# A change to a kernel

A Trainium2 kernel in Tile for eight cores. Each change is traced through the code before it is run; then its result is given, and at the end why.

## The inputs

From the reference program:

~~~python
kernel_name = 'mk_prb_d1_jaxref_r8_b21353'
~~~

The reference program's inputs, by name, type and shape, before any split over the cores:

~~~text
L0_attn_x: bfloat16 [1, 1024, 256]
L0_attn_Wqkv: bfloat16 [256, 768]
L0_attn_Wproj: bfloat16 [256, 256]
L0_attn_lambda_q1: bfloat16 [8]
L0_attn_lambda_k1: bfloat16 [8]
L0_attn_lambda_q2: bfloat16 [8]
L0_attn_lambda_k2: bfloat16 [8]
L0_ffn_w_gating: bfloat16 [2, 256, 1024]
L0_ffn_w_linear: bfloat16 [1024, 256]
~~~

## The kernel

This version passes the check below.

~~~python
import math
import concourse.bass as bass
from concourse import mybir
BF = mybir.dt.bfloat16
F32 = mybir.dt.float32
U16 = mybir.dt.uint16
U32 = mybir.dt.uint32
ACT = mybir.ActivationFunctionType
OP = mybir.AluOpType
AX = mybir.AxisListType
LAMBDA_INIT = 0.8 - 0.6 * math.exp(-0.3 * (2 - 1))
EPS = 1e-5
ALL8 = ("core_a", "core_b", "hbm")
C_GELU = math.sqrt(2.0 / math.pi)
TMIN = 2.0 ** -6
SC = 1.0 / math.sqrt(8.0)
KR = 1.0 / (1.0 - LAMBDA_INIT) ** 2
def max_guarded(nc, tc, cp, wp, pp, every_x, wqkv_sb, wproj_sb, every_y, nlam, nhalf, ident, out):
    V = nc.vector
    G = nc.gpsimd
    dnf = cp.tile([128, 8, 256], BF, name="dnf")
    w_h = cp.tile([128, 2, 2, 8], BF, name="w_h")
    wv_h = cp.tile([128, 2, 16], BF, name="wv_h")
    qk_h = cp.tile([8, 2, 1024], BF, name="qk_h")
    v_h = cp.tile([128, 8, 16], BF, name="v_h")
    a_t = cp.tile([128, 8, 16], F32, name="a_t")
    a_h = cp.tile([128, 2, 8, 16], F32, name="a_h")
    df = cp.tile([128, 8, 16], F32, name="dfg")
    sq = cp.tile([128, 8, 16], F32, name="sqg")
    ss = cp.tile([128, 8], F32, name="ssg")
    rr = cp.tile([128, 8], F32, name="rrg")
    dn_h = cp.tile([128, 8, 16], BF, name="dn_h")
    dn_i = cp.tile([128, 256], BF, name="dn_i")
    fo_i = cp.tile([128, 256], F32, name="fo_i")
    pfa = cp.tile([128, 8, 256], F32, name="pfa")
    foa = cp.tile([128, 8, 256], BF, name="foa")
    with tc.For_i(0, 16, 1) as h:
        for c in range(2):
            G.tensor_copy(out=wv_h[:, c, :], in_=wqkv_sb[:, c, bass.ds(h * 16 + 512, 16)])
        pv = pp.tile([128, 8, 16], F32, name="pv", tag="A", bufs=1)
        for r in range(8):
            for c in range(2):
                nc.tensor.matmul(pv[:, r, :], lhsT=every_x[:, r, c, :], rhs=wv_h[:, c, :], start=(c == 0), stop=(c == 1))
        V.tensor_copy(out=v_h[:], in_=pv[:])
        with tc.For_i(0, 2, 1) as t:
            for c in range(2):
                for k in range(2):
                    G.tensor_copy(out=w_h[:, c, k, :], in_=wqkv_sb[:, c, bass.ds(h * 8 + t * 256 + k * 128, 8)])
            for k in range(2):
                ps = pp.tile([8, 1024], F32, name="ps", tag="S", bufs=3)
                for n in range(2):
                    for c in range(2):
                        nc.tensor.matmul(ps[:, n * 512:(n + 1) * 512], lhsT=w_h[:, c, k, :], rhs=every_x[:, 4 * n:4 * n + 4, c, :],
                                         start=(c == 0), stop=(c == 1))
                V.tensor_copy(out=qk_h[:, k, :], in_=ps[:])
            for i in range(8):
                w = (i + 1) * 128
                ps = pp.tile([128, 1024], F32, name="ps", tag="S", bufs=3)
                for c0 in range(0, w, 512):
                    c1 = min(w, c0 + 512)
                    nc.tensor.matmul(ps[:, c0:c1], lhsT=qk_h[:, 0, i * 128:w], rhs=qk_h[:, 1, c0:c1], start=True, stop=True)
                sc = wp.tile([128, 1024], F32, name="sc", tag="sc", bufs=2)
                nc.scalar.copy(out=sc[:, 0:w], in_=ps[:, 0:w])
                G.affine_select(out=sc[:, i * 128:w], in_=sc[:, i * 128:w], compare_op=OP.is_ge, fill=-3.0e38,
                                base=0, pattern=[[-1, 128]], channel_multiplier=1)
                mx = wp.tile([128, 1], F32, name="mx", tag="mx", bufs=2)
                V.tensor_reduce(out=mx[:], in_=sc[:, 0:w], axis=AX.X, op=OP.max)
                nm = wp.tile([128, 1], F32, name="nm", tag="nm", bufs=2)
                V.tensor_scalar(out=nm[:], in0=mx[:], scalar1=-SC, scalar2=None, op0=OP.mult)
                pe = wp.tile([128, 1024], BF, name="pe", tag="pe", bufs=2)
                nc.scalar.activation(out=pe[:, 0:w], in_=sc[:, 0:w], func=ACT.Exp, scale=SC, bias=nm[:])
                den = wp.tile([128, 1], F32, name="den", tag="den", bufs=2)
                V.reduce_sum(out=den[:], in_=pe[:, 0:w], axis=AX.X)
                V.reciprocal(out=den[:], in_=den[:])
                pt = pp.tile([128, 8, 128], BF, name="ptg", tag="B", bufs=1)
                for j in range(i + 1):
                    nc.tensor.transpose(out=pt[:, j, :], in_=pe[:, j * 128:(j + 1) * 128], identity=ident[:])
                ptg = wp.tile([128, 8, 128], BF, name="pts", tag="pts", bufs=2)
                V.tensor_copy(out=ptg[:, 0:i + 1, :], in_=pt[:, 0:i + 1, :])
                ao = pp.tile([128, 16], F32, name="ao", tag="A", bufs=1)
                for j in range(i + 1):
                    nc.tensor.matmul(ao[:], lhsT=ptg[:, j, :], rhs=v_h[:, j, :], start=(j == 0), stop=(j == i))
                V.tensor_scalar(out=a_t[:, i, :], in0=ao[:], scalar1=den[:], scalar2=None, op0=OP.mult)
            G.tensor_copy(out=a_h[:, bass.ds(t, 1), :, :], in_=a_t[:].unsqueeze(1))
        V.scalar_tensor_tensor(out=df[:], in0=a_h[:, 1], scalar=nlam[:], in1=a_h[:, 0], op0=OP.mult, op1=OP.add)
        V.tensor_tensor(out=sq[:], in0=df[:], in1=df[:], op=OP.mult)
        V.reduce_sum(out=ss[:], in_=sq[:], axis=AX.X)
        V.tensor_scalar(out=ss[:], in0=ss[:], scalar1=KR / 16.0, scalar2=KR * EPS, op0=OP.mult, op1=OP.add)
        G.tensor_tensor(out=rr[:], in0=ss[:], in1=nhalf[:, 0:8], op=OP.pow)
        V.tensor_tensor(out=dn_h[:], in0=df[:], in1=rr[:].unsqueeze(2).to_broadcast([128, 8, 16]), op=OP.mult)
        G.tensor_copy(out=dnf[:, :, bass.ds(h * 16, 16)], in_=dn_h[:])
    with tc.For_i(0, 8, 1) as i:
        G.tensor_copy(out=dn_i[:].unsqueeze(1), in_=dnf[:, bass.ds(i, 1), :])
        pd = pp.tile([128, 2, 128], BF, name="pdg", tag="B", bufs=1)
        for c in range(2):
            nc.tensor.transpose(out=pd[:, c, :], in_=dn_i[:, c * 128:(c + 1) * 128], identity=ident[:])
        dT = wp.tile([128, 2, 128], BF, name="dTg", tag="dTg", bufs=2)
        V.tensor_copy(out=dT[:], in_=pd[:])
        pf = pp.tile([128, 256], F32, name="pfg", tag="A", bufs=1)
        for c in range(2):
            nc.tensor.matmul(pf[:], lhsT=dT[:, c, :], rhs=wproj_sb[:, c, :], start=(c == 0), stop=(c == 1))
        V.tensor_copy(out=fo_i[:], in_=pf[:])
        G.tensor_copy(out=pfa[:, bass.ds(i, 1), :], in_=fo_i[:].unsqueeze(1))
    V.tensor_tensor(out=foa[:], in0=pfa[:], in1=every_y[:], op=OP.add)
    nc.sync.dma_start(out=out[0].rearrange("(n p) f -> p n f", p=128), in_=foa[:])
def input_shard_spec():
    return {
        "L0_attn_x": (None, ALL8, None),
        "L0_ffn_w_gating": (None, None, ALL8),
        "L0_ffn_w_linear": (ALL8, None),
    }
def kernel(tc, ins, outs):
    nc = tc.nc
    x = ins["L0_attn_x"]
    wqkv = ins["L0_attn_Wqkv"]
    wproj = ins["L0_attn_Wproj"]
    wg = ins["L0_ffn_w_gating"]
    wl = ins["L0_ffn_w_linear"]
    out = outs[0]
    with (
        tc.sbuf_pool(name="cst", bufs=1) as cp,
        tc.sbuf_pool(name="wrk", bufs=3) as wp,
        tc.psum_pool(name="ps", bufs=2) as pp,
    ):
        V = nc.vector
        G = nc.gpsimd
        x_sb = cp.tile([128, 256], BF, name="x_sb")
        nc.sync.dma_start(out=x_sb[:], in_=x[0])
        wqkv_sb = cp.tile([128, 2, 768], BF, name="wqkv_sb")
        wqkv_v = wqkv.rearrange("(t p) f -> p t f", p=128)
        nc.scalar.dma_start(out=wqkv_sb[:, :, 0:512], in_=wqkv_v[:, :, 0:512])
        nc.sync.dma_start(out=wqkv_sb[:, :, 512:768], in_=wqkv_v[:, :, 512:768])
        wcat = cp.tile([128, 768], BF, name="wcat")
        nc.sync.dma_start(
            out=wcat[:, 0:512].rearrange("p (g t f) -> p g t f", g=2, t=2),
            in_=wg.rearrange("g (t p) f -> p g t f", p=128),
        )
        nc.sync.dma_start(out=wcat[:, 512:768], in_=wl[:, :])
        lam_sb = cp.tile([128, 4, 8], BF, name="lam_sb")
        for i, nm in enumerate(["L0_attn_lambda_q1", "L0_attn_lambda_q2", "L0_attn_lambda_k1", "L0_attn_lambda_k2"]):
            nc.sync.dma_start(out=lam_sb[:, i, :], in_=ins[nm][:].partition_broadcast(128))
        wproj_sb = cp.tile([128, 2, 256], BF, name="wproj_sb")
        nc.sync.dma_start(out=wproj_sb[:], in_=wproj.rearrange("(t p) f -> p t f", p=128))
        ident = cp.tile([128, 128], BF, name="ident")
        G.memset(ident[:], 0.0)
        G.affine_select(out=ident[:], in_=ident[:], compare_op=OP.not_equal, fill=1.0,
                        base=0, pattern=[[-1, 128]], channel_multiplier=1)
        nhalf = cp.tile([128, 16], F32, name="nhalf")
        G.memset(nhalf[:], -0.5)
        v_sb = cp.tile([128, 8, 2, 17], BF, name="v_sb")
        V.memset(v_sb[:], 1.0)
        epsln = cp.tile([128, 1], F32, name="epsln")
        V.memset(epsln[:], EPS)
        epsr = cp.tile([128, 1], F32, name="epsr")
        V.memset(epsr[:], KR * EPS)
        qkT = cp.tile([128, 2, 1024], BF, name="qkT")
        wga = cp.tile([128, 8, 256], BF, name="wga")
        wua = cp.tile([128, 8, 256], BF, name="wua")
        wda = cp.tile([128, 8, 256], BF, name="wda")
        every_y = cp.tile([128, 8, 256], BF, name="every_y")
        every_x = cp.tile([128, 8, 2, 128], BF, name="every_x")
        recs = cp.tile([128, 32], F32, name="recs")
        ones = cp.tile([128, 1], BF, name="ones")
        V.memset(ones[:], 1.0)
        bad = cp.tile([1, 1], mybir.dt.int32, name="bad")
        oks = cp.tile([1, 8, 32], F32, name="oks")
        groups = [[0, 1, 2, 3], [4, 5, 6], [7]]
        steps = [2, 4, 4, 4, 4, 4, 4, 4, 4, 2]
        dall = [cp.tile([128, len(g) * 2, 128], BF, name=f"dall{i}") for i, g in enumerate(groups)]
        with (
            tc.collective(
                replica_groups=[list(range(8))],
                shared_outs=[qkT[:], v_sb[:], every_x[:], wga[:], wua[:], wda[:], every_y[:]] + [oks[:]] + [d[:] for d in dall],
                sems=8 + len(groups),
            ) as cc,
            tc.manual_schedule(),
        ):
            sqk, sv, sy, sg, su_, sdn, sok, sx = cc.sems[0:8]
            sd = cc.sems[8:]
            st = cp.tile([128, 6], F32, name="st")
            V.bn_stats(out=st[:], in_=x_sb[:])
            mv = cp.tile([128, 2], F32, name="mv")
            V.bn_aggr(out=mv[:], in_=st[:])
            std = cp.tile([128, 1], F32, name="std")
            nc.scalar.activation(out=std[:], in_=mv[:, 1:2], func=ACT.Sqrt, bias=epsln[:])
            warm = cp.tile([128, 1], F32, name="warm")
            nc.scalar.activation(out=warm[:], in_=epsln[:], func=ACT.Exp)
            rstd = cp.tile([128, 1], F32, name="rstd")
            V.reciprocal(out=rstd[:], in_=std[:])
            xnb = cp.tile([128, 256], BF, name="xnb")
            V.tensor_scalar(out=xnb[:], in0=x_sb[:], scalar1=mv[:, 0:1], scalar2=rstd[:],
                            op0=OP.subtract, op1=OP.mult)
            pt = pp.tile([128, 2, 128], BF, name="pt", tag="B", bufs=1)
            for t in range(2):
                nc.tensor.transpose(out=pt[:, t, :], in_=xnb[:, t * 128:(t + 1) * 128], identity=ident[:])
            xnT = cp.tile([128, 2, 128], BF, name="xnT")
            V.tensor_copy(out=xnT[:], in_=pt[:])
            qks = cp.tile([128, 4, 128], BF, name="qks")
            pqs = []
            for t in range(2):
                pq = pp.tile([128, 2, 128], F32, name="pq", tag="S", bufs=3)
                for k in range(2):
                    for c in range(2):
                        f0 = (2 * t + k) * 128
                        nc.tensor.matmul(pq[:, k, :], lhsT=wqkv_sb[:, c, f0:f0 + 128], rhs=xnT[:, c, :],
                                         start=(c == 0), stop=(c == 1))
                pqs.append(pq)
            pvv = pp.tile([128, 256], F32, name="pvv", tag="S", bufs=3)
            for c in range(2):
                nc.tensor.matmul(pvv[:], lhsT=xnT[:, c, :], rhs=wqkv_sb[:, c, 512:768], start=(c == 0), stop=(c == 1))
            vs = cp.tile([128, 256], BF, name="vs")
            nc.scalar.copy(out=qks[:, 0:2, :], in_=pqs[0][:])
            nc.scalar.copy(out=vs[:], in_=pvv[:])
            wqe = cp.tile([128, 768], U16, name="wqe")
            wqm = cp.tile([128, 768], BF, name="wqm")
            wqs = cp.tile([128, 768], BF, name="wqs")
            wq8 = cp.tile([128, 768], BF, name="wq8")
            V.tensor_scalar(out=wqe[:], in0=wcat[:].bitcast(U16), scalar1=0x7F80, scalar2=None, op0=OP.bitwise_and)
            V.tensor_scalar(out=wqm[:], in0=wqe[:].bitcast(BF), scalar1=TMIN, scalar2=24.0, op0=OP.max, op1=OP.mult)
            V.tensor_tensor(out=wqs[:], in0=wcat[:], in1=wqm[:], op=OP.add)
            V.tensor_copy(out=qks[:, 2:4, :], in_=pqs[1][:])
            V.tensor_tensor(out=wq8[:], in0=wqs[:], in1=wqm[:], op=OP.subtract)
            for t in range(2):
                for h in range(2):
                    m = 2 * t + h
                    cc.remote_dma_broadcast_einops(qkT[32 * m:32 * m + 8], qks[64 * h:64 * h + 64, 2 * t:2 * t + 2, :],
                                                   remote_sem=sqk, rearrange="R (S d) k b -> S d k (R b)")
            cc.remote_dma_broadcast_einops(v_sb[:, :, :, 0:16], vs[:].rearrange("p (h s d) -> p h s d", h=2, s=8),
                                           remote_sem=sv, rearrange="R p h S d -> S p R h d")
            for q, (wt, sem) in enumerate(((wga, sg), (wua, su_), (wda, sdn))):
                cc.remote_dma_broadcast_einops(wt[:], wq8[:, q * 256:(q + 1) * 256], remote_sem=sem, repeat="R p f -> S p R f")
            cc.remote_dma_broadcast_einops(every_x[:], xnT[:], remote_sem=sx, repeat="R p k f -> S p R k f")
            xn = cp.tile([128, 256], F32, name="xn")
            xe = cp.tile([128, 256], U32, name="xe")
            xm = cp.tile([128, 256], F32, name="xm")
            xs = cp.tile([128, 256], BF, name="xs")
            xq = cp.tile([128, 256], BF, name="xq")
            lp = cp.tile([128, 2, 8], F32, name="lp")
            ls = cp.tile([128, 2], F32, name="ls")
            le = cp.tile([128, 2], F32, name="le")
            nlam = cp.tile([128, 1], F32, name="nlam")
            V.tensor_tensor(out=lp[:], in0=lam_sb[:, 0:2, :], in1=lam_sb[:, 2:4, :], op=OP.mult)
            V.tensor_scalar(out=xn[:], in0=x_sb[:], scalar1=mv[:, 0:1], scalar2=rstd[:],
                            op0=OP.subtract, op1=OP.mult)
            V.reduce_sum(out=ls[:], in_=lp[:], axis=AX.X)
            nc.scalar.activation(out=le[:], in_=ls[:], func=ACT.Exp)
            V.tensor_scalar(out=xe[:], in0=xn[:].bitcast(U32), scalar1=0x7F800000, scalar2=None, op0=OP.bitwise_and)
            V.tensor_tensor(out=nlam[:], in0=le[:, 1:2], in1=le[:, 0:1], op=OP.subtract)
            V.tensor_scalar(out=xm[:], in0=xe[:].bitcast(F32), scalar1=TMIN, scalar2=24.0, op0=OP.max, op1=OP.mult)
            V.tensor_scalar(out=nlam[:], in0=nlam[:], scalar1=-LAMBDA_INIT, scalar2=None, op0=OP.add)
            V.tensor_tensor(out=xs[:], in0=xn[:], in1=xm[:], op=OP.add)
            V.tensor_tensor(out=xq[:], in0=xs[:], in1=xm[:], op=OP.subtract)
            xqT = cp.tile([128, 2, 128], BF, name="xqT")
            cc.wait_inc(sqk, 64, acquire=[qkT[:]])
            blocks = [(i, j) for i in range(8) for j in [i] + list(range(i))]
            cuts = [0]
            for n in steps:
                cuts.append(cuts[-1] + n)
            assert cuts[-1] == len(blocks)
            acc_t = {}
            first = {}
            prs = {}
            def acc_slot(i):
                key = 1 if i == 7 else 0
                if key not in acc_t:
                    acc_t[key] = pp.tile([128, 4 if key else 28, 17], F32, name=f"acc{key}", tag="A", bufs=1)
                return key, (0 if key else i * 4)
            def scores(k):
                blk = blocks[cuts[k]:cuts[k + 1]]
                sus = [pp.tile([128, 2, 4, 128], F32, name="su", tag="S", bufs=3) for _ in range(2)]
                for bi, (i, j) in enumerate(blk):
                    for p in range(2):
                        for h in range(2):
                            r = 32 * (2 * p + h)
                            nc.tensor.matmul(sus[p][:, h, bi, :], lhsT=qkT[r:r + 8, 1, j * 128:(j + 1) * 128],
                                             rhs=qkT[r:r + 8, 0, i * 128:(i + 1) * 128], start=True, stop=True)
                prs[k] = []
                for p in range(2):
                    nb = len(blk)
                    pr = wp.tile([128, 2, 4, 128], BF, name="pr", tag="pr", bufs=6)
                    nc.scalar.activation(out=pr[:, :, 0:nb, :], in_=sus[p][:, :, 0:nb, :], func=ACT.Exp, scale=SC)
                    for bi, (i, j) in enumerate(blk):
                        if i == j:
                            G.affine_select(out=pr[:, :, bi, :], in_=pr[:, :, bi, :], compare_op=OP.is_ge,
                                            fill=0.0, base=0, pattern=[[0, 2], [1, 128]], channel_multiplier=-1)
                    prs[k].append(pr)
            def values(k, p, tiles=range(8)):
                blk = blocks[cuts[k]:cuts[k + 1]]
                for bi, (i, j) in enumerate(blk):
                    if i not in tiles:
                        continue
                    key, m0 = acc_slot(i)
                    for h in range(2):
                        nc.tensor.matmul(acc_t[key][:, m0 + 2 * p + h, :], lhsT=prs[k][p][:, h, bi, :], rhs=v_sb[:, j, h, :],
                                         start=(key not in first), stop=(j == max(i - 1, 0)), skip_group_check=True)
                        first[key] = True
            def run(*lists):
                lists = [list(x) for x in lists]
                while any(lists):
                    for x in lists:
                        if x:
                            x.pop(0)()
            def norm_ops(gi, tail):
                g = groups[gi]
                n = len(g)
                key, m0 = acc_slot(g[0])
                a = acc_t[key][:, m0:m0 + 4 * n, :]
                rec = recs[:, g[0] * 4:(g[-1] + 1) * 4]
                A = wp.tile([128, n * 4, 16], F32, name="A", tag="A", bufs=2)
                Av = A[:].rearrange("p (n t h) d -> p n t (h d)", n=n, t=2)
                df = wp.tile([128, n * 2, 16], F32, name="df", tag="df", bufs=2)
                sq = wp.tile([128, n * 2, 16], F32, name="sq", tag="sq", bufs=2)
                ss = wp.tile([128, n * 2], F32, name="ss", tag="ss", bufs=2)
                rr = wp.tile([128, n * 2], F32, name="rr", tag="rr", bufs=2)
                rq = wp.tile([128, n * 2], F32, name="rq", tag="rq", bufs=2)
                drr[gi] = (df, rr)
                ops = [
                    lambda: V.reciprocal(out=rec, in_=a[:, :, 16]),
                    lambda: V.tensor_tensor(out=A[:], in0=a[:, :, 0:16],
                                            in1=rec.unsqueeze(2).to_broadcast([128, n * 4, 16]), op=OP.mult),
                    lambda: V.scalar_tensor_tensor(out=df[:].rearrange("p (n h) d -> p n (h d)", n=n), in0=Av[:, :, 1, :],
                                                   scalar=nlam[:], in1=Av[:, :, 0, :], op0=OP.mult, op1=OP.add),
                    lambda: V.tensor_tensor(out=sq[:], in0=df[:], in1=df[:], op=OP.mult),
                    lambda: V.reduce_sum(out=ss[:], in_=sq[:], axis=AX.X),
                ]
                if tail:
                    ops += [
                        lambda: nc.scalar.activation(out=rq[:], in_=ss[:], func=ACT.Sqrt, scale=KR / 16.0, bias=epsr[:]),
                        lambda: V.reciprocal(out=rr[:], in_=rq[:]),
                    ]
                else:
                    def rs():
                        V.tensor_scalar(out=ss[:], in0=ss[:], scalar1=KR / 16.0, scalar2=KR * EPS, op0=OP.mult, op1=OP.add)
                        G.tensor_tensor(out=rr[:], in0=ss[:], in1=nhalf[:, 0:n * 2], op=OP.pow)
                    ops.append(rs)
                return ops
            drr = {}
            def send(gi, tag="B"):
                df, rr = drr[gi]
                n = len(groups[gi])
                dn = wp.tile([128, n * 32], BF, name="dn", tag=f"dn{gi}", bufs=1)
                dT = wp.tile([n * 32, 128], BF, name="dT", tag=f"dT{gi}", bufs=1)
                pd = pp.tile([n * 32, 128], BF, name="pd", tag=tag, bufs=3 if tag == "S" else 1)
                def fin():
                    V.tensor_copy(out=dT[:], in_=pd[:])
                    cc.remote_dma_broadcast_einops(dall[gi][:], dT[:], remote_sem=sd[gi],
                                                   repeat="R (m d) b -> S (R d) m b", sizes={"d": 16})
                return [
                    lambda: V.tensor_tensor(out=dn[:].rearrange("p (m d) -> p m d", d=16), in0=df[:],
                                            in1=rr[:].unsqueeze(2).to_broadcast([128, n * 2, 16]), op=OP.mult),
                    lambda: nc.tensor.transpose(out=pd[:], in_=dn[:], identity=ident[:]),
                    fin,
                ]
            gu = cp.tile([128, 2, 8, 128], BF, name="gu")
            act = cp.tile([128, 1024], BF, name="act")
            actq = cp.tile([128, 1024], BF, name="actq")
            s1 = cp.tile([128, 1024], BF, name="s1")
            s2 = cp.tile([128, 1024], BF, name="s2")
            th = cp.tile([128, 1024], F32, name="th")
            ge = cp.tile([128, 1024], BF, name="ge")
            ae = cp.tile([128, 1024], U16, name="ae")
            am = cp.tile([128, 1024], BF, name="am")
            asm = cp.tile([128, 1024], BF, name="asm")
            gg = gu[:, 0].rearrange("p a b -> p (a b)")
            uu = gu[:, 1].rearrange("p a b -> p (a b)")
            def ffn_up(g, f):
                pg = pp.tile([128, 4, 128], F32, name="pg", tag="B", bufs=1)
                for hh in range(4):
                    for t in range(2):
                        nc.tensor.matmul(pg[:, hh, :],
                                         lhsT=(wua if g else wga)[:, 4 * f + hh, t * 128:(t + 1) * 128],
                                         rhs=xqT[:, t, :], start=(t == 0), stop=(t == 1))
                dst = gu[:, g, 4 * f:4 * f + 4, :]
                if g == 0:
                    V.tensor_copy(out=dst, in_=pg[:])
                else:
                    V.tensor_scalar(out=dst, in0=pg[:], scalar1=0.5, scalar2=None, op0=OP.mult)
            def gelu_a(f):
                sl = slice(f * 512, (f + 1) * 512)
                return [
                    lambda: V.tensor_tensor(out=s1[:, sl], in0=gg[:, sl], in1=gg[:, sl], op=OP.mult),
                    lambda: V.tensor_scalar(out=s1[:, sl], in0=s1[:, sl], scalar1=0.044715, scalar2=1.0, op0=OP.mult, op1=OP.add),
                    lambda: V.tensor_tensor(out=s2[:, sl], in0=s1[:, sl], in1=gg[:, sl], op=OP.mult),
                    lambda: nc.scalar.activation(out=th[:, sl], in_=s2[:, sl], func=ACT.Tanh, scale=C_GELU),
                ]
            def gelu_b(f):
                sl = slice(f * 512, (f + 1) * 512)
                return [
                    lambda: V.scalar_tensor_tensor(out=ge[:, sl], in0=th[:, sl], scalar=1.0, in1=gg[:, sl], op0=OP.add, op1=OP.mult),
                    lambda: V.tensor_tensor(out=act[:, sl], in0=ge[:, sl], in1=uu[:, sl], op=OP.mult),
                    lambda: V.tensor_scalar(out=ae[:, sl], in0=act[:, sl].bitcast(U16), scalar1=0x7F80, scalar2=None, op0=OP.bitwise_and),
                    lambda: V.tensor_scalar(out=am[:, sl], in0=ae[:, sl].bitcast(BF), scalar1=TMIN, scalar2=24.0, op0=OP.max, op1=OP.mult),
                    lambda: V.tensor_tensor(out=asm[:, sl], in0=act[:, sl], in1=am[:, sl], op=OP.add),
                    lambda: V.tensor_tensor(out=actq[:, sl], in0=asm[:, sl], in1=am[:, sl], op=OP.subtract),
                ]
            pos = []
            def ffn_down(f):
                if f == 0:
                    pos.append(pp.tile([128, 256], F32, name="po", tag="B", bufs=1))
                po = pos[0]
                for k in range(4 * f, 4 * f + 4):
                    nc.tensor.matmul(po[:], lhsT=actq[:, k * 128:(k + 1) * 128], rhs=wda[:, k, :],
                                     start=(k == 0), stop=(k == 7))
            def ffn_fin(filler):
                po = pos[0]
                ff = cp.tile([128, 256], BF, name="ff")
                V.tensor_copy(out=ff[:], in_=po[:])
                filler()
                yy = cp.tile([128, 256], BF, name="yy")
                V.tensor_tensor(out=yy[:], in0=ff[:], in1=x_sb[:], op=OP.add)
                cc.remote_dma_broadcast_einops(every_y[:], yy[:], remote_sem=sy, repeat="R p f -> S p R f")
            fos = [cp.tile([128, len(g), 256], BF, name=f"fo{gi}") for gi, g in enumerate(groups)]
            pfs = {}
            def project(gi):
                n = len(groups[gi])
                pfs[gi] = pp.tile([128, n, 256], F32, name="pf", tag="S", bufs=3)
                for ii in range(n):
                    for h in range(2):
                        nc.tensor.matmul(pfs[gi][:, ii, :], lhsT=dall[gi][:, 2 * ii + h, :], rhs=wproj_sb[:, h, :],
                                         start=(h == 0), stop=(h == 1))
            def finish(gi):
                g = groups[gi]
                V.tensor_tensor(out=fos[gi][:], in0=pfs[gi][:], in1=every_y[:, g[0]:g[-1] + 1, :], op=OP.add)
            def store(gi, eng):
                g = groups[gi]
                eng.dma_start(out=out[0, g[0] * 128:(g[-1] + 1) * 128, :].rearrange("(n p) f -> p n f", p=128), in_=fos[gi][:])
            def vals(k, tiles=range(8)):
                values(k, 0, tiles)
                values(k, 1, tiles)
            def vals(k, tiles=range(8)):
                values(k, 0, tiles)
                values(k, 1, tiles)
            scores(0)
            scores(1)
            pt2 = pp.tile([128, 2, 128], BF, name="pt2", tag="B", bufs=1)
            for t in range(2):
                nc.tensor.transpose(out=pt2[:, t, :], in_=xq[:, t * 128:(t + 1) * 128], identity=ident[:])
            V.tensor_copy(out=xqT[:], in_=pt2[:])
            scores(2)
            cc.wait_inc(sg, 16, acquire=[wga[:]])
            ffn_up(0, 0)
            cc.wait_inc(sv, 16, acquire=[v_sb[:]])
            vals(0)
            g0 = gelu_a(0)
            run(g0[:3])
            scores(3)
            g0[3]()
            vals(1)
            ffn_up(0, 1)
            g1 = gelu_a(1)
            scores(4)
            vals(2)
            n0 = norm_ops(0, False)
            run(n0[:2], g1[:2])
            cc.wait_inc(su_, 16, acquire=[wua[:]])
            b0 = gelu_b(0)
            run(g1[2:3], n0[2:3])
            ffn_up(1, 0)
            scores(5)
            g1[3]()
            vals(3)
            run(n0[3:], b0[:2])
            ffn_up(1, 1)
            scores(6)
            vals(4)
            b1 = gelu_b(1)
            run(b0[2:], b1[:2])
            cc.wait_inc(sdn, 16, acquire=[wda[:]])
            scores(7)
            vals(5)
            t0 = send(0)
            t0[0]()
            scores(8)
            t0[1]()
            vals(6)
            run(b1[2:4])
            t0[2]()
            run(b1[4:])
            ffn_down(0)
            vals(7, range(7))
            scores(9)
            n1 = norm_ops(1, False)
            run(n1[:3])
            ffn_down(1)
            vals(7, [7])
            vals(8)
            values(9, 0)
            values(9, 1)
            cc.wait_inc(sd[0], 16, acquire=[dall[0][:]])
            project(0)
            ffn_fin(n1[3])
            n2 = norm_ops(2, True)
            run(n2[:4], n1[4:])
            run(n2[4:])
            t2 = send(2, "B")
            t1 = send(1, "S")
            t2[0]()
            t1[0]()
            t2[1]()
            t1[1]()
            t2[2]()
            t1[2]()
            okc = cp.tile([128, 32], F32, name="okc")
            okq = cp.tile([128, 32], BF, name="okq")
            V.tensor_scalar(out=okc[:], in0=recs[:], scalar1=1e-30, scalar2=1e30, op0=OP.max, op1=OP.min)
            V.tensor_tensor(out=okq[:], in0=okc[:], in1=recs[:], op=OP.is_equal)
            pk = pp.tile([1, 32], F32, name="pk", tag="B", bufs=1)
            nc.tensor.matmul(pk[:], lhsT=ones[:], rhs=okq[:], start=True, stop=True)
            okn = cp.tile([1, 32], F32, name="okn")
            V.tensor_copy(out=okn[:], in_=pk[:])
            cc.remote_dma_broadcast_einops(oks[:], okn[:], remote_sem=sok, repeat="R p b -> S p R b")
            cc.wait_inc(sy, 16, acquire=[every_y[:]])
            finish(0)
            store(0, nc.sync)
            cc.wait_inc(sd[1], 16, acquire=[dall[1][:]])
            project(1)
            finish(1)
            store(1, nc.sync)
            cc.wait_inc(sd[2], 16, acquire=[dall[2][:]])
            project(2)
            finish(2)
            store(2, nc.scalar)
            cc.wait_inc(sx, 16, acquire=[every_x[:]])
            cc.wait_inc(sok, 16, acquire=[oks[:]])
            okt = cp.tile([1, 1], F32, name="okt")
            V.reduce_sum(out=okt[:], in_=oks[:].rearrange("p a b -> p (a b)"), axis=AX.X)
            V.tensor_scalar(out=bad[:], in0=okt[:], scalar1=-1.0, scalar2=32768.0, op0=OP.mult, op1=OP.add)
        nbad = nc.values_load(bad[0:1, 0:1], min_val=0, max_val=32768, skip_runtime_bounds_check_because="a count of flags")
        with tc.If(nbad > 0, preferred_fallthrough_block=False):
            max_guarded(nc, tc, cp, wp, pp, every_x, wqkv_sb, wproj_sb, every_y, nlam, nhalf, ident, out)
~~~

## The check

Each version is built for the chip and then run in the instruction-level simulator with its race detector on. The run must end, and the outputs must be finite and agree with the reference within bounds. A version can fail by a data race, a semaphore race, a deadlock, NaN or inf, wrong values, a read of memory that it has not written, or a refusal by the build. The simulator fills memory that was never written with NaN and refuses most reads of bytes that still belong to an earlier tile. Tile gives a tile its slot at its first write; tiles of one tag take their slots in the order in which the code first writes them, while other ready work may be reordered; a deadlock over slots is found when the kernel is built. The race detector takes semaphore waits and drains, with what follows from them, as order. Queue order serves between TensorE's matmuls and transposes, except in the row-tile case below; on another engine it does not order a compute instruction's write after an earlier compute instruction's read, whatever the distance. It also counts as data races, when nothing orders them, two engines on one PSUM bank and 32-partition quadrant, reads included; two matmuls from different row tiles of one tiling mode into one bank and quadrant; and two Pool instructions in which different Q7 cores both read or both write the same 16 partitions, the cores being counted from each operand's start partition. A wait on an engine's compute instruction covers its earlier compute instructions. Most reads of SBUF or PSUM bytes last written under another tensor's name are refused, padding included.

## Change 1, to the kernel above

~~~diff
--- before.py
+++ after.py
@@ -164,7 +164,7 @@
         V.memset(ones[:], 1.0)
         bad = cp.tile([1, 1], mybir.dt.int32, name="bad")
         oks = cp.tile([1, 8, 32], F32, name="oks")
-        groups = [[0, 1, 2, 3], [4, 5, 6], [7]]
+        groups = [[0, 1, 2, 3], [4, 5], [6, 7]]
         steps = [2, 4, 4, 4, 4, 4, 4, 4, 4, 2]
         dall = [cp.tile([128, len(g) * 2, 128], BF, name=f"dall{i}") for i, g in enumerate(groups)]
         with (
@@ -261,10 +261,10 @@
             first = {}
             prs = {}
             def acc_slot(i):
-                key = 1 if i == 7 else 0
+                key = 1 if i >= 6 else 0
                 if key not in acc_t:
-                    acc_t[key] = pp.tile([128, 4 if key else 28, 17], F32, name=f"acc{key}", tag="A", bufs=1)
-                return key, (0 if key else i * 4)
+                    acc_t[key] = pp.tile([128, 8 if key else 24, 17], F32, name=f"acc{key}", tag="A", bufs=1)
+                return key, (i - 6 if key else i) * 4
             def scores(k):
                 blk = blocks[cuts[k]:cuts[k + 1]]
                 sus = [pp.tile([128, 2, 4, 128], F32, name="su", tag="S", bufs=3) for _ in range(2)]
@@ -345,8 +345,9 @@
                     V.tensor_copy(out=dT[:], in_=pd[:])
                     cc.remote_dma_broadcast_einops(dall[gi][:], dT[:], remote_sem=sd[gi],
                                                    repeat="R (m d) b -> S (R d) m b", sizes={"d": 16})
+                eng = V if gi == 2 else G
                 return [
-                    lambda: V.tensor_tensor(out=dn[:].rearrange("p (m d) -> p m d", d=16), in0=df[:],
+                    lambda: eng.tensor_tensor(out=dn[:].rearrange("p (m d) -> p m d", d=16), in0=df[:],
                                             in1=rr[:].unsqueeze(2).to_broadcast([128, n * 2, 16]), op=OP.mult),
                     lambda: nc.tensor.transpose(out=pd[:], in_=dn[:], identity=ident[:]),
                     fin,
@@ -378,7 +379,7 @@
             def gelu_a(f):
                 sl = slice(f * 512, (f + 1) * 512)
                 return [
-                    lambda: V.tensor_tensor(out=s1[:, sl], in0=gg[:, sl], in1=gg[:, sl], op=OP.mult),
+                    lambda: G.tensor_tensor(out=s1[:, sl], in0=gg[:, sl], in1=gg[:, sl], op=OP.mult),
                     lambda: V.tensor_scalar(out=s1[:, sl], in0=s1[:, sl], scalar1=0.044715, scalar2=1.0, op0=OP.mult, op1=OP.add),
                     lambda: V.tensor_tensor(out=s2[:, sl], in0=s1[:, sl], in1=gg[:, sl], op=OP.mult),
                     lambda: nc.scalar.activation(out=th[:, sl], in_=s2[:, sl], func=ACT.Tanh, scale=C_GELU),
@@ -415,11 +416,16 @@
                 n = len(groups[gi])
                 pfs[gi] = pp.tile([128, n, 256], F32, name="pf", tag="S", bufs=3)
                 for ii in range(n):
+                    if gi == 2 and ii == 1:
+                        V.tensor_tensor(out=fos[gi][:, 0, :], in0=pfs[gi][:, 0, :], in1=every_y[:, 6, :], op=OP.add)
                     for h in range(2):
                         nc.tensor.matmul(pfs[gi][:, ii, :], lhsT=dall[gi][:, 2 * ii + h, :], rhs=wproj_sb[:, h, :],
                                          start=(h == 0), stop=(h == 1))
             def finish(gi):
                 g = groups[gi]
+                if gi == 2:
+                    V.tensor_tensor(out=fos[gi][:, 1, :], in0=pfs[gi][:, 1, :], in1=every_y[:, 7, :], op=OP.add)
+                    return
                 V.tensor_tensor(out=fos[gi][:], in0=pfs[gi][:], in1=every_y[:, g[0]:g[-1] + 1, :], op=OP.add)
             def store(gi, eng):
                 g = groups[gi]
@@ -466,40 +472,38 @@
             b1 = gelu_b(1)
             run(b0[2:], b1[:2])
             cc.wait_inc(sdn, 16, acquire=[wda[:]])
-            scores(7)
-            vals(5)
             t0 = send(0)
             t0[0]()
+            scores(7)
+            vals(5, range(6))
+            n1 = norm_ops(1, False)
+            run(n1[:2])
             scores(8)
             t0[1]()
+            vals(5, [6])
             vals(6)
-            run(b1[2:4])
+            run(b1[2:4], n1[2:4])
             t0[2]()
-            run(b1[4:])
+            run(b1[4:], n1[4:])
+            t1 = send(1, "S")
+            t1[0]()
             ffn_down(0)
-            vals(7, range(7))
             scores(9)
-            n1 = norm_ops(1, False)
-            run(n1[:3])
             ffn_down(1)
-            vals(7, [7])
+            vals(7)
             vals(8)
+            ffn_fin(t1[1])
+            t1[2]()
             values(9, 0)
             values(9, 1)
             cc.wait_inc(sd[0], 16, acquire=[dall[0][:]])
             project(0)
-            ffn_fin(n1[3])
             n2 = norm_ops(2, True)
-            run(n2[:4], n1[4:])
-            run(n2[4:])
+            run(n2)
+            cc.wait_inc(sd[1], 16, acquire=[dall[1][:]])
+            project(1)
             t2 = send(2, "B")
-            t1 = send(1, "S")
-            t2[0]()
-            t1[0]()
-            t2[1]()
-            t1[1]()
-            t2[2]()
-            t1[2]()
+            run(t2)
             okc = cp.tile([128, 32], F32, name="okc")
             okq = cp.tile([128, 32], BF, name="okq")
             V.tensor_scalar(out=okc[:], in0=recs[:], scalar1=1e-30, scalar2=1e30, op0=OP.max, op1=OP.min)
~~~

### Trace

1. Hunks in order.
   - `groups` becomes sizes 4, 2, 2, which resizes `dall` and `fos`.
   - `acc_slot` puts tiles 6 and 7 in `acc1`; shapes become 24 and 8 by 17, tag "A", bufs=1.
   - `send` multiplies on `G` for gi 0 and 1.
   - `gelu_a` squares on `G`.
   - `project(2)` gets a VectorE add between its two tiles, and `finish(2)` handles only the second.
   - The schedule reorders `vals(5)`, `norm_ops(1)`, `send(0)`, `send(1)`, `ffn_fin`, and adds a `cc.wait_inc(sd[1], 16, ...)` with `project(1)` before `send(2)`.

2. Group shapes. For gi=1, n=2: `dn` is [128,64], `dT` and `pd` are [64,128], and `dall[1]` is [128,4,128], so m=4 with d=16. `project` reads index 2*ii+h, at most 3. `recs` columns are 0:16, 16:24, 24:32, covering all 32. The store of group 2 covers rows 768 to 1024 from a [128,2,256] tile. The shapes agree.

3. `acc` slots. `acc0` takes 24·17·4 = 1632 bytes and `acc1` 544, each under a 2048-byte bank. `(i - 6 if key else i) * 4` gives 20 for tile 5, 0 for tile 6, 4 for tile 7. The start flag is set once per key; later columns find clear bits and overwrite, which is the Trainium skill's PSUM idiom for groups sharing a bank. Indices are sound.

4. Is `acc0` finished before `acc1` is first written? The cuts are 0, 2, 6, 10, 14, 18, 22, 26, 30, 34, 36. Tile 5 is blocks 15 to 20, tile 6 is 21 to 27, tile 7 is 28 to 35. k=4 is 14 to 17, all i≤5; k=5 is 18 to 21, so only its last block is tile 6. `vals(5, range(6))` ends `acc0`, `run(n1[:2])` is its last reader, then `vals(5, [6])` opens `acc1`. The slot of tag "A" is therefore free in code order.

5. Splitting `vals(5)` keeps `prs[5]` alive longer. Tag "pr" has bufs=6 and each k uses two. At `scores(8)`, `prs[5]`, `prs[6]` and `prs[7]` hold all six, because `vals(5, [6])`, the last reader of both `prs[5]` tiles, stands after `scores(8)`. In the old order `vals(5)` preceded `scores(8)`, leaving four held. Is this a cycle? On TensorE the order is scores(8) matmuls, `t0[1]`, `vals(5, [6])`. The matmuls need two `su` slots, both free by the time the k=7 exps are done. Those exps need the `prs[4]` slots, already released by `vals(4)`. The exp of k=8 on ScalarE waits for TensorE's `vals(5, [6])`, which waits for `n1[1]` on VectorE, not for that exp. By engine queues it resolves. If the slot must be found at the exp's place in code order under `tc.manual_schedule()`, no slot is free there and the build would stop; that builder behaviour is not printed. This stays a possible deadlock.

6. `scores(9)`: `vals(6)` precedes it, so 7 and 8 hold four slots and k=9 takes the last two. Fits.

7. Tag "B", bufs=1: the last `pg`, then `pd` of group 0 (`t0[1]`, read in `t0[2]`), `po` (`ffn_down(0)`, read in `ffn_fin`), `pd` of group 2, `pk`. Each reader stands before the next first write. `actq` is complete for each half: `b0[2:]` earlier, `b1[4:]` before `ffn_down(0)`.

8. Tag "S", bufs=3, from k=9 to the first `project(1)`: `su` of k=9 twice, `pd` of group 1, `pf` of group 0, `pf` of group 1. `t1[2]` reads `pd` after `t1[1]`, with the add and broadcast of `yy` between them. `pf` of group 0 waits for `finish(0)`, and group 1's `pf` can take a slot an exp released. No cycle there.

9. GpSimd operands. `G.tensor_tensor` reads `df`, `rr` or `gg` and writes `dn` or `s1`, all SBUF and all from partition 0, so each core keeps its own 16 partitions. No PSUM operand appears, which is what the Trainium skill's GPSIMD page forbids.

10. `project(2)`: both `pf` columns lie in one bank (2·1024 bytes). VectorE reads column 0 before TensorE writes column 1; both are accesses to one tile, and Tile serializes same-bank pairs of two engines within a tensor. The second `start` clears bits only, not data. `every_y[:, 6, :]` is read after `cc.wait_inc(sy, 16, ...)`. Closed.

11. The new wait. The added lines are `cc.wait_inc(sd[1], 16, acquire=[dall[1][:]])` and `project(1)`. The tail after `oks` has no hunk, so it still holds, after `store(0, nc.sync)`, the same wait and `project(1)`, then `finish(1)`. `sd[1]` is now waited on twice.

12. How many increments reach `sd[1]`? `fin` runs once for gi=1, from `t1[2]()`: one `remote_dma_broadcast_einops` with `remote_sem=sd[gi]`. For scale, `sqk` gets four broadcasts and one `wait_inc(sqk, 64)`, so a broadcast is worth 16. Every other semaphore is waited on once, for exactly its total. Increments to `sd[1]` total 16; the waits ask for 16 and 16.

13. Does the second wait consume a further 16? The name is `wait_inc` with an amount, not a threshold, so two calls ask for 32 in all. Nothing in the code supplies the other 16: `t1` is not run again and no other call uses `sd[1]`. Every core runs the same code, so all stop before the second `project(1)`. Were it a plain threshold, the second `project(1)` would only recompute the same values into a new `pf` slot, harmlessly.

14. Weighing. Steps 5 and 11 to 13 point to the same class. The second wait on `sd[1]`, for increments that never come, is the firmer; the slot shortage at `scores(8)` is possible and would appear at the build. Values, bounds, operands and bank use closed in steps 2 to 4 and 7 to 10. The forecast is a deadlock, with the cores stuck at the leftover `cc.wait_inc(sd[1], 16, ...)`.

Verdict before the run: it deadlocks (chance of passing: 6 in 100).

### Result

The version deadlocked.

~~~text
concourse.bass_interp.DeadlockException: Deadlock detected!
 Core 7 deadlocked waiting for Sem114 (DVE_88), sem=72 is_ge 75 in instruction I-788
 Core 7 deadlocked waiting for Sem110 (collective_9_88), sem=16 is_ge 32 in instruction I-1758
~~~

## Trying a fix

Steps 11 to 13 found it: Sem110 reads `sem=16 is_ge 32`, the one broadcast against two `cc.wait_inc(sd[1], 16, ...)`. The tail's `project(1)` needs 32. Sem114 (DVE_88) stands at 72, by count `finish(0)`; likely `store(2, nc.scalar)` wants 75, `finish(2)`. The old tail pair must go, keeping the early one.

~~~diff
--- before.py
+++ after.py
@@ -517,6 +517,4 @@
             finish(0)
             store(0, nc.sync)
-            cc.wait_inc(sd[1], 16, acquire=[dall[1][:]])
-            project(1)
             finish(1)
             store(1, nc.sync)
~~~

One announced count of 16 on `sd[1]` now meets the single broadcast, and `finish(1)` reads the `pf` written by the early `project(1)`. That tile stays live until `finish(1)`, beside the `pf` of groups 0 and 2: three tiles for the three slots of tag "S", with `finish(0)` freeing one earlier. The code past the old stop stays unproven, since a race there could have been hidden. Chance of passing: 88 in 100.

The patched version passed the check.

The run confirms that one announced count of 16 on `sd[1]` frees the tail, and it shows no race behind the stop; the patched version was not run on a chip. The patch cures the fault and gives up nothing of the change. "must go" is too strong: dropping the early pair would also restore one count, but would undo the early `project(1)`. The Pool multiplies were not tested alone.

## Why change 1 failed

By the tools' settled behaviour, each `cc.wait_inc` declares a further count, and later accesses of its `acquire=` buffers wait for the running total. A `repeat=` push adds 2 from each of eight senders, 16 in all. Before the change the tail pair stood alone, so its total was 16.

A chip would hang too: the Trainium skill's page on debugging hangs lists unsatisfiable semaphore waits as a cause, and nothing else in the code increments `sd[1]`.

The trace in hindsight. The forecast before the first run was right, and steps 11 to 13 decided it. Step 13 took the adding-up reading from the name `wait_inc`, a guess that the message bears out.

Step 14 is false in placing "the cores stuck at the leftover `cc.wait_inc(sd[1], 16, ...)`": that call executes nothing, and what is held is the matmuls of the second `project(1)` that read `dall[1]`.

Step 5's open doubt, a slot shortage at `scores(8)`, is settled: the build finished and the simulator ran. The patched version keeps that order of `scores(8)` and `vals(5, [6])` and passes, so it is no fault there.

To carry over. When a wait and its consumer are moved earlier in a multi-core kernel, check that the old pair is gone, and sum the declared `cc.wait_inc` amounts for each semaphore against the increments actually sent.
